# A change to a kernel

A Trainium2 kernel in raw Bass. Each change is traced through the code before it is run; then its result is given, and at the end why.

## The inputs

The reference program's inputs, by name, type and shape:

~~~text
x: float32 [3125, 256]
src: int32 [103125]
dst: int32 [103125]
edge_attr_64: float32 [103125, 64]
edge_type_6: int32 [103125]
edge_weight1: float32 [103125, 1]
node_type_3: int32 [3125]
L0_gnn_Wk: float32 [3, 256, 256]
L0_gnn_bk: float32 [3, 256]
L0_gnn_Wq: float32 [3, 256, 256]
L0_gnn_bq: float32 [3, 256]
L0_gnn_Wv: float32 [3, 256, 256]
L0_gnn_bv: float32 [3, 256]
L0_gnn_Wa: float32 [3, 256, 256]
L0_gnn_ba: float32 [3, 256]
L0_gnn_rel_pri: float32 [6, 4]
L0_gnn_rel_att: float32 [6, 4, 64, 64]
L0_gnn_rel_msg: float32 [6, 4, 64, 64]
L0_gnn_skip: float32 [3]
L0_gnn_ln_g: float32 [3, 256]
L0_gnn_ln_b: float32 [3, 256]
L1_gnn_W_node: float32 [256, 128]
L1_gnn_b_node: float32 [128]
L1_gnn_W_edge: float32 [256, 128]
L1_gnn_b_edge: float32 [128]
L1_gnn_W_mlp: float32 [128, 256]
L1_gnn_b_mlp: float32 [256]
L2_gnn_W1: float32 [320, 256]
L2_gnn_b1: float32 [256]
L2_gnn_W2: float32 [256, 256]
L2_gnn_b2: float32 [256]
L2_gnn_Wg: float32 [320, 256]
L2_gnn_bg: float32 [256]
L2_gnn_gamma: float32 [256]
L2_gnn_beta: float32 [256]
L3_gnn_W1: float32 [256, 256]
L3_gnn_a_src1: float32 [8, 32]
L3_gnn_a_dst1: float32 [8, 32]
L3_gnn_b1: float32 [256]
L3_gnn_W2: float32 [256, 256]
L3_gnn_a_src2: float32 [8, 32]
L3_gnn_a_dst2: float32 [8, 32]
L3_gnn_b2: float32 [256]
~~~

## The kernel

This version passes the check below. Parts that the changes do not touch are left out, as marked.

~~~python
from contextlib import ExitStack
import concourse.bass as bass
from concourse import mybir
F32 = mybir.dt.float32
F32R = mybir.dt.float32r
BF16 = mybir.dt.bfloat16
I32 = mybir.dt.int32
ALU = mybir.AluOpType
ACT = mybir.ActivationFunctionType
AX = mybir.AxisListType
P = 128
D = 256
# ... lines 13 to 15 left out
RELS = 6
# ... lines 17 to 19 left out
U = 3
# ... lines 21 to 33 left out
START = 16
# ... lines 35 to 40 left out
    def turn(self):
        self.eng.sem_clear(self.sem)
        self.n = 0
# ... lines 44 to 49 left out
def gnn(nc, a, out, n_nodes, n_edges):
# ... lines 51 to 56 left out
    GROUPS = NS // U
    TURNS = GROUPS // 2
# ... lines 59 to 114 left out
    iota_row = sb(top, "iota_row", [P, P])
# ... lines 116 to 132 left out
    def prepare():
        with Stage(("consts", "stats_ready", "t_ready", "red_ready", "row_ready", "lo_ready",
# ... lines 135 to 160 left out
            use = st.sb("use", [NS, 2, 2])
# ... lines 162 to 179 left out
            with nc.Block() as block:
# ... lines 181 to 229 left out
                def _(dve):
# ... lines 231 to 240 left out
                    v.tensor_copy(iota_row[:, :], row128_i[:, :])
# ... lines 242 to 416 left out
    def typed_tables():
        with Stage(("masks", "hm", "hT_ps", "hT", "qkv", "kv", "kvT_ps", "kvT", "rel", "rel_a", "rel_v",
                    "weights_ready", "hot", "stored", "link_dve", "zeroed", "b_ready"), ("w_in", "types_in", "b_in", "rel_in", "k_out")) as st:
# ... lines 420 to 425 left out
            DK = D // H0
            rel = st.sb("rel", [P, 2, 2, RELS, DK])
# ... lines 428 to 444 left out
            with nc.Block() as block:
# ... lines 446 to 450 left out
                def _(sp):
# ... lines 452 to 463 left out
                    for h in range(H0):
                        half = slice((h % 2) * 64, (h % 2) * 64 + 64)
                        for n, w in enumerate(("rel_att", "rel_msg")):
                            sp.dma_start(rel[half, n, h // 2, :, :],
# ... lines 468 to 481 left out
                def _(act):
# ... lines 483 to 485 left out
                    def types(b):
                        nc.scalar.copy(hot3[:, :], type_rows[:, ds(b * P, P)]).then_inc(S["hot"], 1)
                    def finish_block(b, ahead):
                        if ahead:
# ... lines 490 to 495 left out
                        for n in range(2):
                            act.wait_ge(S["rel"], START + 4 * b + 2 * n + 1)
# ... lines 498 to 506 left out
                def _(dve):
# ... lines 508 to 525 left out
                    for c in range(2):
                        last = v.tensor_tensor(rel[:, 0, c, :, :], rel[:, 0, c, :, :],
# ... lines 528 to 531 left out
                    link(v.tensor_tensor(mine[:, :, :], type_f[:, :].unsqueeze(2).to_broadcast(wide),
                                         iota_row[:, 0:RELS].unsqueeze(1).to_broadcast(wide), ALU.is_equal))
                    link(v.tensor_scalar(other[:, :, :], mine[:, :, :], -1.0, BIG, ALU.add, ALU.mult))
                    def finish_block(b, ahead):
# ... lines 536 to 538 left out
                        if ahead:
                            mask_turned(b + 1)
                        dve.wait_ge(S["stored"], START + b)
                        for n in range(2):
                            dve.wait_ge(S["rel"], START + 4 * b + 2 * n + 2)
# ... lines 544 to 549 left out
                def _(pe):
# ... lines 551 to 556 left out
                    def finish_block(b, ahead):
                        pe.wait_ge(S["hT"], START + b + 1)
                        pe.wait_ge(S["kvT"], START + b)
                        for lo, hi in ((0, 512), (512, 3 * D)):
# ... lines 561 to 564 left out
                            pe.wait_ge(S["hot"], START + b + 1)
# ... lines 566 to 568 left out
                        if ahead:
# ... lines 570 to 575 left out
                        for n in range(2):
                            for c in range(2):
                                pe.wait_ge(S["rel_v" if c else "rel_a"], START + 2 * b + n)
                                for y in range(2):
                                    half = slice(y * DK, (y + 1) * DK)
                                    last = nc.tensor.matmul(psR[c][:, y * 512:y * 512 + RELS * DK], kvT[half, 2 * n + c, :],
                                                            rel[half, n, c, :, :].rearrange("p r d -> p (r d)"),
                                                            start=True, stop=True)
                                last.then_inc(S["rel"], 1)
# ... lines 585 to 607 left out
    def slot_rows_in(eng, slot, i):
        eng.wait_ge(slot_landed[slot], 16 * SLOTS * (i + 1 + TURNS * group_passes[0]))
# ... lines 610 to 630 left out
    def blocks_of(eng, row, count=1):
        _, values = nc.values_load_multi_w_load_instructions(
            work[0:1, ds(row, count), 2:4], engines=[eng.engine], min_val=0, max_val=NS * NB,
            skip_runtime_bounds_check_because=BOUNDED)
        return [(values[2 * n], values[2 * n + 1]) for n in range(count)]
    def block_number(b):
        return nc.s_assert_within(b, 0, NB - 1, skip_runtime_bounds_check_because=BOUNDED)
    def dst_of(s):
        return dst_rel[:, ds(s * SLOTS + SLOTS, SLOTS)]
    def one_hot(out, rel, columns=None):
        return nc.vector.tensor_tensor(out, rel.unsqueeze(2).to_broadcast([P, SLOTS, P]),
                                       (iota_row[:, :] if columns is None else columns).unsqueeze(1).to_broadcast([P, SLOTS, P]), ALU.is_equal)
    def gather_groups(pool, S, table, idx, rows, stage_idx, freed, lead, read, per_group):
        nc.gpsimd.tensor_copy(stage_idx[:, 0, :], idx[:, 0:U * SLOTS]).then_inc(S["idx_staged"], 1)
        with pool.Fori(0, TURNS) as i:
# ... lines 646 to 666 left out
    def typed_pass():
# ... lines 668 to 670 left out
        WT = 2 * UT * H0
        BACK = WT + T_LANES
        with Stage(("idx_staged", "hotrow", "expanded", "x_hotrow", "x_expanded", "expand_read", "rows_read", "scored",
                    "to_scan_ps", "deltas", "exped", "totalled", "back_ps", "messages", "onehot", "x_onehot", "summed",
# ... lines 675 to 682 left out
            hot = st.sb("hot", [P, UT, SLOTS, P])
            xhot = st.sb("xhot", [P, SLOTS, P])
# ... lines 685 to 697 left out
            rel = st.sb("rel", [P, SLOTS])
# ... lines 699 to 733 left out
            with nc.Block() as block:
                @block.gpsimd
                def _(pool):
# ... lines 737 to 739 left out
                    def group(q, g):
                        pool.wait_ge(S["idx_staged"], START + q + 1)
                        for u in range(UT):
                            slot = UT * g + u
                            pool.wait_ge(S["summed"], START + UT * q + u - 4)
                            hold(pool, held)
                            for j in range(SLOTS):
                                pool.indirect_dma_start(
                                    out=rows[:, slot, j, :], out_offset=None, in_=kv_table,
                                    in_offset=bass.IndirectOffsetOnAxis(ap=stage_idx[:, g, u * SLOTS + j:u * SLOTS + j + 1], axis=0),
                                ).then_inc(typed_landed[slot], 16)
                    PER_TURN = T_SLOTS // UT
                    stage(0, 0)
                    with pool.Fori(0, T_TURNS) as i:
                        for g in range(PER_TURN):
                            q = PER_TURN * i + g
                            group(q, g)
# ... lines 757 to 759 left out
                    group(T_GROUPS, 0)
                @block.sync
                def _(sp):
# ... lines 763 to 803 left out
                    def group(q, first=False):
                        for u in range(UT):
                            s = UT * (q + 1) + u
                            extra_query_rows(s)
                            sp.wait_ge(S["rows_read"], START + s + 1)
                            hold(sp, held)
                            dst_rows(s + UT, u)
                            sp.wait_ge(S["expanded"], START + 2 * s + 2)
                            hold(sp, held)
                            query_rows(s + UT, u)
                            if u == 0:
                                sp.wait_ge(S["totalled"], START + q + 1)
                                hold(sp, held)
                                penalties(q + 1)
                                if not first:
                                    store(q - 1, 1)
                        store(q, 0)
# ... lines 821 to 835 left out
                    group(0, True)
                    with sp.Fori(1, T_GROUPS) as q:
                        group(q)
# ... lines 839 to 853 left out
                def _(dve):
# ... lines 855 to 877 left out
                    def extra_hots(q, u):
# ... lines 879 to 881 left out
                        with dve.If(more):
                            x0, x1 = extras_typed(dve, s + 1)
                            link(v.tensor_scalar(rel[:, :], minus_rel[:, ds(s * SLOTS, SLOTS)], -1.0, None, ALU.mult))
                            with dve.Fori(x0, x1) as x:
# ... lines 886 to 888 left out
                                link(v.tensor_scalar(rel[:, :], rel[:, :], -float(P), None, ALU.add))
                                one_hot(xhot[:, :, :], rel[:, :]).then_inc(S["x_onehot"], 1)
                                dve.wait_ge(S["x_onehot"], START + x + 1)
# ... lines 892 to 911 left out
                    def edge_weights(q):
# ... lines 913 to 924 left out
                        weights = back_view()[:, :, 0:WT]
                        link(v.reciprocal(total[:, :, :], total[:, :, :]))
                        link(v.tensor_tensor(weights, weights, total[:, :, :], ALU.mult))
                    def messages(slot, u):
                        for half in range(2):
                            at = (half * UT + u) * H0
                            values = rows[:, slot, half * HALF:(half + 1) * HALF, D:2 * D].rearrange("p j (h d) -> p j h d", h=H0)
                            last = v.tensor_tensor(values, values, back_view()[:, :, at:at + H0].unsqueeze(3).to_broadcast(
                                [P, HALF, H0, D // H0]), ALU.mult)
                        last.then_inc(S["messages"], 1)
                    def group(q, g, turn, first=False):
                        slot = UT * g
                        ahead_slot = (slot + UT) % T_SLOTS
                        ahead_turn = turn + (slot + UT) // T_SLOTS
                        link.turn()
                        segment_maxima(q)
                        edge_scores(q + 1, 0, ahead_slot, ahead_turn, (0,))
                        if not first:
                            extra_hots(q - 1, 1)
                        segment_totals(q)
                        edge_scores(q + 1, 0, ahead_slot, ahead_turn, (1,))
                        edge_weights(q)
                        messages(slot, 0)
                        extra_hots(q, 0)
                        link(edge_scores(q + 1, 1, ahead_slot + 1, ahead_turn))
                        spread_types(q + 1)
                        messages(slot + 1, 1)
# ... lines 952 to 959 left out
                    group(0, 0, 0, True)
                    with dve.Fori(0, T_TURNS - 1) as i:
                        for g in range(PER_TURN):
                            group(PER_TURN * i + g + 1, (g + 1) % PER_TURN, i + (g + 1) // PER_TURN)
                    for q in range(PER_TURN * (T_TURNS - 1) + 1, T_GROUPS):
                        group(q, q % PER_TURN, q // PER_TURN)
# ... lines 966 to 968 left out
                def _(act):
# ... lines 970 to 981 left out
                    def make_hot(q, u):
# ... lines 983 to 985 left out
                        for j in range(SLOTS):
                            last = nc.scalar.activation(hot[:, u, j, :], iota_row[:, :], ACT.Square,
                                                        bias=minus_rel[:, ds(s * SLOTS + j, 1)])
                        link(last)
                        nc.scalar.activation(hot[:, u, :, :], hot[:, u, :, :], ACT.Relu, bias=ones_col[:, :],
                                             scale=-1.0).then_inc(S["onehot"], 1)
# ... lines 992 to 1027 left out
                    def group(q, first=False):
                        make_extra_hotrows(q + 1, 0)
                        exponentials(q)
                        if not first:
                            take_sums(q - 1, 1)
                        make_extra_hotrows(q + 1, 1)
                        for u in range(UT):
                            make_hot(q, u)
                        for u in range(UT):
                            make_hotrow(q + 2, u, 16 * q + 48)
                        take_sums(q, 0)
# ... lines 1039 to 1043 left out
                    group(0, True)
                    TURN = 1
                    with act.Fori(0, (T_GROUPS - 1) // TURN) as i:
                        for g in range(TURN):
                            group(TURN * i + g + 1)
                    for q in range((T_GROUPS - 1) // TURN * TURN + 1, T_GROUPS):
                        group(q)
                    take_sums(T_GROUPS - 1, 1)
                @block.tensor
                def _(pe):
# ... lines 1054 to 1086 left out
                    def scatter(q, u, slot):
                        s = UT * q + u
                        more = more_of(pe, s + 1)
                        pe.wait_ge(S["messages"], START + s + 1)
                        pe.wait_ge(S["onehot"], START + s + 1)
                        pe.wait_ge(S["opened"], START + s - 1)
                        sum_up(psM[u], hot[:, u, :, :], slot).then_inc(S["summed"], 1)
                        with pe.If(more):
                            x0, x1 = extras_typed(pe, s + 1)
                            pe.wait_ge(S["opened"], START + s + 1)
                            hold(pe, held)
                            with pe.Fori(x0, x1) as x:
                                pe.wait_ge(S["x_onehot"], START + x + 1)
                                pe.wait_ge(S["x_opened"], START + x)
                                sum_up(psM[u], xhot, slot).then_inc(S["x_summed"], 1)
                            pe.wait_ge(S["x_opened"], START + x1)
                            hold(pe, held)
# ... lines 1104 to 1111 left out
                    def turn_back(q):
                        pe.wait_ge(S["totalled"], START + q + 1)
                        pe.wait_ge(S["messages"], START + UT * q)
# ... lines 1115 to 1121 left out
                    def group(q, g, before):
                        turn_scores(q)
                        expand(q + 1, 0)
                        if before is not None:
                            scatter(q - 1, 1, UT * before + 1)
                        turn_back(q)
                        expand(q + 1, 1)
                        scatter(q, 0, UT * g)
# ... lines 1130 to 1133 left out
                    group(0, 0, None)
                    with pe.Fori(0, T_TURNS - 1) as i:
                        for g in range(PER_TURN):
                            group(PER_TURN * i + g + 1, (g + 1) % PER_TURN, g)
                    for q in range(PER_TURN * (T_TURNS - 1) + 1, T_GROUPS):
                        group(q, q % PER_TURN, (q - 1) % PER_TURN)
                    scatter(T_GROUPS - 1, 1, UT * ((T_GROUPS - 1) % PER_TURN) + 1)
    def typed_combine():
        G = H0 * RELS
        with Stage(("flags", "flag_rows", "coefs", "coef_cols", "comb", "hot", "summed", "added", "link_dve", "link_act",
                    "acted"), ("loads", "values", "node_in")) as st:
            S = st.sem
            SIDES = 4
# ... lines 1147 to 1156 left out
            hot = st.sb("hot", [NS, 2, SIDES, P])
# ... lines 1158 to 1160 left out
            with nc.Block() as block:
# ... lines 1162 to 1188 left out
                def _(dve):
# ... lines 1190 to 1238 left out
                    for b in range(NB):
                        if b >= 2:
                            dve.wait_ge(S["summed"], START + b - 1)
                        for side in range(SIDES):
                            last = v.tensor_scalar(hot[:, b % 2, side, :], iota_row[0:NS, :], nodes[:, side, b:b + 1], None, ALU.is_equal)
                        last.then_inc(S["hot"], 1)
# ... lines 1245 to 1252 left out
                def _(pe):
# ... lines 1254 to 1262 left out
                    for b in range(NB):
                        pe.wait_ge(S["hot"], START + b + 1)
                        if b >= 2:
                            pe.wait_ge(S["added"], START + b - 1)
                        for side in range(SIDES):
                            last = nc.tensor.matmul(psM[b % 2][:, 0:SUM_W], hot[:, b % 2, side, :], comb[:, side, :],
# ... lines 1269 to 1273 left out
    def weighted_pass(table):
        with Stage(("idx_staged", "onehot", "x_onehot", "summed", "x_summed", "x_added", "added", "link_dve")) as st:
# ... lines 1276 to 1278 left out
            rel = st.sb("rel", [P, SLOTS])
            hot = st.sb("hot", [P, U, SLOTS, P])
            xhot = st.sb("xhot", [P, SLOTS, P])
            psM = [st.ps(f"psM{n}", [P, 512]) for n in range(2)]
            psZ = st.ps("psZ", [P, 512])
            with nc.Block() as block:
# ... lines 1285 to 1288 left out
                def _(dve):
                    v = nc.vector
                    link = Link(dve, S["link_dve"])
                    def make_hot(s, n):
                        for j in range(SLOTS):
                            last = v.tensor_scalar(hot[:, n, j, :], iota_row[:, :], dst_rel[:, ds(s * SLOTS + SLOTS + j, 1)],
                                                   weight[:, ds(s * SLOTS + j, 1)], ALU.is_equal, ALU.mult)
                        last.then_inc(S["onehot"], 1)
# ... lines 1297 to 1299 left out
                    with dve.Fori(0, TURNS) as i:
                        for n in range(2 * U):
# ... lines 1302 to 1309 left out
                            with dve.If(more):
                                dve.wait_ge(S["added"], START + s + 1)
                                hold(dve, held)
                                link(v.tensor_copy(rel[:, :], dst_of(s)))
                                with dve.Fori(x0, x1) as x:
                                    link.turn()
                                    link(v.tensor_scalar(rel[:, :], rel[:, :], -float(P), None, ALU.add))
                                    for j in range(SLOTS):
                                        last = v.tensor_scalar(xhot[:, j, :], iota_row[:, :], rel[:, j:j + 1],
                                                               weight[:, ds(s * SLOTS + j, 1)], ALU.is_equal, ALU.mult)
                                    last.then_inc(S["x_onehot"], 1)
# ... lines 1321 to 1325 left out
                def _(pe):
# ... lines 1327 to 1330 left out
                    with pe.Fori(0, TURNS) as i:
                        for n in range(2 * U):
                            s = 2 * U * i + n
                            x0, x1, _, more = work_of(pe, s + 1)
                            pe.wait_ge(S["onehot"], START + s + 1)
                            slot_rows_in(pe, n, i)
                            pe.wait_ge(S["added"], START + s - 1)
                            sum_up(psM[n % 2], hot[:, n % U, :, :], n).then_inc(S["summed"], 1)
                            with pe.If(more):
                                with pe.Fori(x0, x1) as x:
                                    pe.wait_ge(S["x_onehot"], START + x + 1)
                                    pe.wait_ge(S["x_added"], START + x)
                                    sum_up(psZ, xhot, n).then_inc(S["x_summed"], 1)
    def edge_mlp_pass():
        with Stage(("onehot", "x_onehot", "pre_ps", "pre", "gate", "rT_ps", "rT", "core", "msg", "summed", "added", "x_summed",
# ... lines 1346 to 1354 left out
            rel = st.sb("rel", [P, SLOTS])
            hot = st.sb("hot", [P, SLOTS, P])
            xhot = st.sb("xhot", [P, SLOTS, P])
# ... lines 1358 to 1371 left out
            with nc.Block() as block:
# ... lines 1373 to 1391 left out
                def _(dve):
                    v = nc.vector
                    link = Link(dve, S["link_dve"])
                    for tile in (table_tile, pre, gate, rT, msg, hot, NODE, psC[0], psC[1]):
# ... lines 1396 to 1400 left out
                    with dve.Fori(0, PAIRS) as i:
                        for u in range(2):
# ... lines 1403 to 1405 left out
                            for k in range(HALF):
# ... lines 1407 to 1424 left out
                                if k == 0:
                                    dve.wait_ge(S["summed"], START + s)
                                    hold(dve, held)
                                    link(v.tensor_copy(rel[:, :], dst_of(s - 1)))
                                    one_hot(hot[:, :, :], rel[:, :]).then_inc(S["onehot"], 1)
                                if k == HALF - 1:
# ... lines 1431 to 1434 left out
                                    with dve.If(more):
                                        with dve.Fori(x0, x1) as x:
                                            link.turn()
                                            link(v.tensor_scalar(rel[:, :], rel[:, :], -float(P), None, ALU.add))
                                            one_hot(xhot[:, :, :], rel[:, :]).then_inc(S["x_onehot"], 1)
# ... lines 1440 to 1473 left out
                def _(pe):
# ... lines 1475 to 1486 left out
                    with pe.Fori(0, PAIRS) as i:
                        for u in range(2):
                            s = 2 * i + u
                            x0, x1, _, more = work_of(pe, s)
                            for k in range(HALF):
# ... lines 1492 to 1518 left out
                                if k == LATE:
                                    pe.wait_ge(S["msg"], START + SLOTS * s + 2 * LATE)
                                    pe.wait_ge(S["onehot"], START + s + 1)
                                    pe.wait_ge(S["added"], START + s)
                                    pe.wait_ge(S["x_added"], START + x0)
                                    sum_up(psM, hot, 1 - u).then_inc(S["summed"], 1)
                                if k == HALF - 1:
                                    with pe.If(more):
                                        with pe.Fori(x0, x1) as x:
                                            pe.wait_ge(S["x_onehot"], START + x + 1)
                                            pe.wait_ge(S["added"], START + s + 1)
                                            pe.wait_ge(S["x_added"], START + x)
                                            sum_up(psM, xhot, 1 - u).then_inc(S["x_summed"], 1)
    def normed(act, out_tile, b, scale=None, bias=None):
        return nc.scalar.activation(out_tile, X[:, block_of(b), :].squeeze(1), ACT.Relu, bias=nmr[:, ds(b, 1)], scale=rstd[:, ds(b, 1)])
    def finish_typed():
        with Stage(("prep", "sk", "tm", "tT_ps", "tT", "trans", "h", "mixed", "var", "std", "norm_ready", "normed",
                    "hot", "affine", "affine_used", "link_dve"), ("w_in",)) as st:
# ... lines 1537 to 1562 left out
            with nc.Block() as block:
# ... lines 1564 to 1574 left out
                def _(act):
# ... lines 1576 to 1578 left out
                    with act.Fori(0, NB) as b:
# ... lines 1580 to 1584 left out
                        nc.scalar.copy(hot3[:, :], type_rows[:, ds(b * P, P)]).then_inc(S["hot"], 1)
# ... lines 1586 to 1591 left out
                    with act.Fori(0, NB) as b:
                        act.wait_ge(S["affine"], START + b)
                        nc.scalar.copy(hot3[:, :], type_rows[:, ds(b * P, P)]).then_inc(S["hot"], 1)
# ... lines 1595 to 1642 left out
                def _(pe):
                    pe.wait_ge(S["w_in"], 16 * 8)
                    with pe.Fori(0, NB) as b:
# ... lines 1646 to 1654 left out
                        pe.wait_ge(S["hot"], START + b + 1)
                        nc.tensor.matmul(psY[:, 0:D], hot3[:, :], ba[:, :], start=False,
                                         stop=True).then_inc(S["trans"], 1)
                    with pe.Fori(0, NB) as b:
                        pe.wait_ge(S["hot"], START + NB + b + 1)
# ... lines 1660 to 1912 left out
    def gat_pass(layer, dst_split):
        with Stage(("idx_staged", "scored", "hotrow", "expanded", "x_hotrow", "x_expanded", "to_scan_ps",
                    "scanned", "back_ps", "diffed", "weights", "messages", "msg_cols", "onehot", "summed", "delta", "factors",
                    "combined", "rows_read", "zeroed", "x_onehot", "x_summed", "x_delta", "x_factors", "x_combined", "link_dve", "link_act"),
# ... lines 1917 to 1922 left out
            hotrow = st.sb("hotrow", [P, U, SLOTS, P], F32R)
            xhotrow = st.sb("xhotrow", [P, SLOTS, P], F32R)
            hot = st.sb("hot", [P, U, SLOTS, P])
            xhot = st.sb("xhot", [P, SLOTS, P])
            msg = st.sb("msg", [P, 2, SLOTS, MSG_W])
            pens = st.sb("pens", [LANES, 2, 2, SUPER], BF16)
            seg = st.sb("seg", [LANES, SUPER])
            et = st.sb("et", [P, SLOTS, U, H3])
            diff = st.sb("diff", [P, 2, SLOTS, U, H3])
            zeros = st.sb("zeros", [P, 2], F32R)
            rel = st.sb("rel", [P, SLOTS])
            absent = st.sb("absent", [P, 1])
            dm = st.sb("dm", [P, H3])
            low = st.sb("low", [P, 2, H3])
            fx = st.sb("fx", [P, 2, H3])
            part = st.sb("part", [P, GAT_W])
            mark = st.sb("mark", [P, 1])
            best = st.sb("best", [P, NB, H3])
            psE = st.ps("psE", [P, 512])
            psX = st.ps("psX", [P, SUPER])
            psU = st.ps("psU", [P, 512])
# ... lines 1944 to 1949 stand in the diff
            def group_view(tile):
                return tile[:, 0:SLOTS * LANES].rearrange("p (j u h) -> p j u h", j=SLOTS, u=U)
            with nc.Block() as block:
                @block.gpsimd
                def _(pool):
                    gather_groups(pool, S, g_table[layer - 1], src_idx, rows, stage_idx, S["messages"], 5, S["scored"], 1)
                @block.sync
                def _(sp):
                    by_super = a["dst_row"].rearrange("(s e) -> s e", e=SUPER)
                    def dst_rows(s, u):
                        sp.dma_start(dst_row[:, u, :], by_super[ds(s, 1), :].squeeze(0).partition_broadcast(P)
                                     ).then_inc(S[f"dst{u}"], 16)
                    def penalties(q, g):
                        for u in range(U):
                            sp.dma_start(pens[u * H3:(u + 1) * H3, g, :, :],
                                         pen_table[ds(U * q + u, 1), 0:2, :].squeeze(0).partition_broadcast(H3)
                                         ).then_inc(S[f"pens{g}"], 16)
                    def group_rows(q):
                        for u in range(U):
                            dst_rows(U * q + u, u)
                    group_rows(0)
# ... lines 1971 to 1976 left out
                    with sp.Fori(0, TURNS - 1) as i:
                        for g in range(2):
                            q = 2 * i + g
                            sp.wait_ge(S["rows_read"], START + q + 2)
                            group_rows(q + 2)
                            sp.wait_ge(S["scanned"], START + q + 2)
                            penalties(q + 3, 1 - g)
                    for u in range(U):
                        sp.wait_ge(S[f"dst{u}"], 16 * GROUPS)
                    sp.wait_ge(S["pens0"], 16 * U * TURNS + 16 * U)
                    sp.wait_ge(S["pens1"], 16 * U * TURNS)
                @block.vector
                def _(dve):
                    v = nc.vector
                    link = Link(dve, S["link_dve"])
                    def edge_scores(i, g):
                        q = 2 * i + g
                        for u in range(U):
                            slot_rows_in(dve, U * g + u, i)
                        dve.wait_ge(S["expanded"], START + U * q + U)
                        link(v.tensor_tensor(et[:, :, :, :], split_view(0),
                                             rows[:, U * g:U * g + U, :, D:GAT_W].rearrange("p u j h -> p j u h"), ALU.add))
                        link(v.tensor_tensor(et[:, :, :, :], split_view(1), et[:, :, :, :], ALU.add))
# ... lines 2000 to 2006 stand in the diff
                        link(v.tensor_scalar(absent[:, :], sums[:, MSG_W - 1:MSG_W], -RAISE, None, ALU.add))
                        v.scalar_tensor_tensor(dm[:, :], found, absent[:, :], best_b, ALU.add, ALU.subtract).then_inc(count, 1)
                        v.scalar_tensor_tensor(best_b, found, absent[:, :], best_b, ALU.add, ALU.max)
                    def add_scaled(sums, b, count):
                        at = NODE[:, ds(b, 1), :].squeeze(1).rearrange("p (h c) -> p h c", h=H3)
                        wide = [P, H3, HW3]
                        v.tensor_tensor(part[:, :].rearrange("p (h c) -> p h c", h=H3),
                                        sums[:, 0:GAT_W].rearrange("p (h c) -> p h c", h=H3),
                                        fx[:, 1, :].unsqueeze(2).to_broadcast(wide), ALU.mult)
                        link(v.tensor_tensor(at, at, fx[:, 0, :].unsqueeze(2).to_broadcast(wide), ALU.mult))
                        v.tensor_tensor(at, at, part[:, :].rearrange("p (h c) -> p h c", h=H3), ALU.add).then_inc(count, 1)
                    def combine(s, n, ahead, ahead_u, block):
# ... lines 2019 to 2025 stand in the diff
                            raise_max(psZ, b, S["x_delta"])
                            dve.wait_ge(S["x_factors"], START + x + 1)
                            add_scaled(psZ, b, S["x_combined"])
                            dve.wait_ge(S["x_combined"], START + x + 1)
                            hold(dve, held)
                        link.turn()
                        with dve.If(more):
                            link(v.tensor_copy(rel[:, :], dst_of(s)))
                            next_block()
                        link.turn()
                        dve.wait_ge(S["summed"], START + s + 1)
                        raise_max(psM[n], block_number(b0), S["delta"])
                        make_hot(ahead, ahead_u)
                        dve.wait_ge(S["factors"], START + s + 1)
                        add_scaled(psM[n], block_number(b0), S["combined"])
                        with dve.If(more):
                            x0, x1 = extras_of(dve, s + 1)
                            with dve.If(more - 1):
                                with dve.Fori(x0, x1 - 1) as x:
                                    link.turn()
# ... lines 2046 to 2050 left out
                    def messages(i, g, u):
                        slot = U * g + u
                        s = 6 * i + slot
                        n = slot % 2
                        dve.wait_ge(S["summed"], START + s - 1)
                        v.tensor_tensor(msg[:, n, :, GAT_W:GAT_W + H3], group_view(psW)[:, :, u, :],
                                        first[:, ds(s * SLOTS, SLOTS)].unsqueeze(2).to_broadcast([P, SLOTS, H3]), ALU.mult)
                        if u == 0:
                            dve.wait_ge(S["weights"], START + 2 * i + g + 1)
                        v.tensor_tensor(
                            msg[:, n, :, 0:GAT_W].rearrange("p j (h c) -> p j h c", h=H3)[:, :, :, 0:HW3 - 1],
                            rows[:, slot, :, 0:D].rearrange("p j (h c) -> p j h c", h=H3),
                            group_view(psU)[:, :, u, :].unsqueeze(3).to_broadcast([P, SLOTS, H3, HW3 - 1]),
                            ALU.mult).then_inc(S["messages"], 1)
                    def segment_maxima(i, g):
                        q = 2 * i + g
                        dve.wait_ge(S[f"pens{g}"], 16 * U * i + 16 * U)
                        dve.wait_ge(S["to_scan_ps"], START + q + 1)
                        hold(dve, held)
                        link(v.tensor_tensor_scan(lanes, pens[:, g, 0, :], lanes, -BIG, ALU.add, ALU.max))
                        v.tensor_tensor_scan(seg[:, ::-1], pens[:, g, 1, ::-1], psX[0:LANES, ::-1], -BIG, ALU.add,
                                             ALU.max).then_inc(S["scanned"], 1)
                    def differences(i, g):
                        q = 2 * i + g
# ... lines 2075 to 2116 stand in the diff
                    def rows_one_hot(out, u, b):
                        flat = out.rearrange("n j p -> n (j p)")
                        link(nc.scalar.activation(flat, dst_row[:, u, :], ACT.Square, bias=minus_node[:, ds(b, 1)]))
                        return nc.scalar.activation(flat, flat, ACT.Relu, bias=ones_col[:, :], scale=-1.0)
                    def make_hotrow(q, u):
                        s = U * q + u
                        (b0, _), = blocks_of(act, s + 1)
                        link.turn()
                        act.wait_ge(S[f"dst{u}"], 16 * q + 16)
                        act.wait_ge(S["expanded"], START + s - 2)
                        hold(act, held)
                        rows_one_hot(hotrow[:, u, :, :], u, block_number(b0)).then_inc(S["hotrow"], 1)
                    def make_extra_hotrows(q):
                        for u in range(U):
                            (b0, more), = blocks_of(act, U * q + u + 1)
                            with act.If(more):
                                x0, x1 = extras_of(act, U * q + u + 1)
                                with act.Fori(x0, x1) as x:
                                    link.turn()
                                    act.wait_ge(S["x_expanded"], START + x)
                                    hold(act, held)
# ... lines 2138 to 2141 left out
                        link.turn()
                        act.wait_ge(delta, turn)
                        nc.scalar.activation(low[:, 0, :], dm[:, :], ACT.Relu)
                        link(nc.scalar.activation(low[:, 1, :], dm[:, :], ACT.Relu, scale=-1.0))
                        nc.scalar.activation(fx[:, :, :], low[:, :, :], ACT.Exp, scale=-1.0).then_inc(count, 1)
                    def make_factors(s):
                        (_, more), = blocks_of(act, s + 1)
                        factors(S["delta"], START + s + 1, S["factors"])
                        with act.If(more):
                            x0, x1 = extras_of(act, s + 1)
                            with act.Fori(x0, x1) as x:
                                factors(S["x_delta"], START + x + 1, S["x_factors"])
                    def message_columns(i, g, u):
                        slot = U * g + u
                        s = 6 * i + slot
                        act.wait_ge(S["combined"], START + s - 1)
                        hold(act, held)
                        nc.scalar.activation(msg[:, slot % 2, :, MSG_W - 1], first[:, ds(s * SLOTS, SLOTS)], ACT.Copy, scale=RAISE)
                        nc.scalar.activation(
                            msg[:, slot % 2, :, 0:GAT_W].rearrange("p j (h c) -> p j h c", h=H3)[:, :, :, HW3 - 1],
                            diff[:, g, :, u, :], ACT.Exp).then_inc(S["msg_cols"], 1)
# ... lines 2163 to 2168 stand in the diff
                        s = 6 * i + U * g
                        message_columns(i, g, 0)
                        message_columns(i, g, 1)
                        make_factors(s)
                        if ahead:
                            make_hotrow(q + 2, 0)
                        message_columns(i, g, 2)
# ... lines 2176 to 2186 stand in the diff
                        for u in range(U):
                            make_hotrow(q, u)
                        make_extra_hotrows(q)
                    weights(0, 0)
                    with act.Fori(0, TURNS - 1) as i:
                        for g in range(2):
                            group(i, g, True)
                    for g in range(2):
                        group(TURNS - 1, g, False, g == 1)
                @block.tensor
                def _(pe):
                    def expand(q, u):
                        s = U * q + u
                        (b0, more), = blocks_of(pe, s + 1)
                        def bring(onehots, b, fresh):
                            for j in range(SLOTS):
                                at = (j * U + u) * 2 * H3
                                last = nc.tensor.matmul(psE[:, at:at + 2 * H3], onehots[:, j, :],
                                                        dst_split[:, ds(b, 1), :, :].rearrange("p b n h -> p (b n h)"), start=(fresh and j == 0),
                                                        stop=True, skip_group_check=True)
                            return last
# ... lines 2208 to 2223 left out
                    def scatter(s, u, n):
                        pe.wait_ge(S["messages"], START + s + 1)
                        pe.wait_ge(S["msg_cols"], START + s + 1)
                        pe.wait_ge(S["onehot"], START + s + 1)
                        pe.wait_ge(S["combined"], START + s - 1)
                        sum_up(psM[n], hot[:, u, :, :], n).then_inc(S["summed"], 1)
                    def scatter_extra(s, n):
                        (_, more), = blocks_of(pe, s + 1)
                        with pe.If(more):
                            x0, x1 = extras_of(pe, s + 1)
                            with pe.Fori(x0, x1) as x:
                                pe.wait_ge(S["x_onehot"], START + x + 1)
                                pe.wait_ge(S["x_combined"], START + x)
                                sum_up(psZ, xhot, n).then_inc(S["x_summed"], 1)
                    def turn_scores(q):
                        pe.wait_ge(S["scored"], START + q + 1)
                        for j in range(SLOTS):
                            last = nc.tensor.transpose(psX[0:LANES, j * P:(j + 1) * P],
                                                       et[:, j, :, :].rearrange("p u h -> p (u h)"), ident[:, :])
                        last.then_inc(S["to_scan_ps"], 1)
                    def turn_back(q):
                        pe.wait_ge(S["scanned"], START + q + 1)
                        hold(pe, held)
                        for j in range(SLOTS):
                            last = nc.tensor.transpose(psW[:, j * LANES:(j + 1) * LANES], seg[:, j * P:(j + 1) * P],
                                                       ident[0:LANES, 0:LANES])
                        last.then_inc(S["back_ps"], 1)
                    def group(i, g, next_scores, next_rows):
# ... lines 2252 to 2265 stand in the diff
                                expand(q + 2, u)
                    pe.wait_ge(S["zeroed"], START + 1)
                    for u in range(U):
                        expand(0, u)
                    turn_scores(0)
                    turn_back(0)
                    for u in range(U):
                        expand(1, u)
                    with pe.Fori(0, TURNS - 1) as i:
                        for g in range(2):
                            group(i, g, True, True)
                    group(TURNS - 1, 0, True, False)
                    group(TURNS - 1, 1, False, False)
    def gat_normalise(layer, last_layer):
        with Stage(("link_dve", "done"), ("w_in", "stored")) as st:
            S = st.sem
            bb = st.sb("bb", [P, D])
            inv = st.sb("inv", [P, NB, H3])
            heads = head_sums()
            by_head = X[:, :, :].rearrange("p b (h c) -> p b h c", h=H3)
# ... lines 2286 to 2385 left out
~~~

## The check

Each version is built for the chip and then run in the instruction-level simulator with its race detector on. The run must end, and the outputs must be finite and agree with the reference within bounds. A version can fail by a data race, a semaphore race, a deadlock, NaN or inf, wrong values, a read of memory that it has not written, or a refusal by the build. The simulator fills memory that was never written with NaN and refuses most reads of bytes that still belong to an earlier tile. The race detector takes semaphore waits and drains, with what follows from them, as order. Queue order serves between TensorE's matmuls and transposes, except in the row-tile case below; on another engine it does not order a compute instruction's write after an earlier compute instruction's read, whatever the distance. It also counts as data races, when nothing orders them, two engines on one PSUM bank and 32-partition quadrant, reads included; two matmuls from different row tiles of one tiling mode into one bank and quadrant; and two Pool instructions in which different Q7 cores both read or both write the same 16 partitions, the cores being counted from each operand's start partition. A wait on an engine's compute instruction covers its earlier compute instructions. Most reads of SBUF or PSUM bytes last written under another tensor's name are refused, padding included.

## Change 1, to the kernel above

~~~diff
--- before.py
+++ after.py
@@ -1944,6 +1944,7 @@
             psW = st.ps("psW", [P, 512])
             psM = [st.ps(f"psM{n}", [P, 512]) for n in range(2)]
             psZ = st.ps("psZ", [P, 512])
+            columns = psU[:, 512 - P:512]
             lanes = psX[0:LANES, :]
             def split_view(n):
                 return psE[:, 0:SLOTS * U * 2 * H3].rearrange("p (j u n h) -> p j u n h", j=SLOTS, u=U, n=2)[:, :, :, n, :]
@@ -2000,7 +2001,7 @@
                         v.scalar_tensor_tensor(et[:, :, :, :], et[:, :, :, :], 0.2, et[:, :, :, :], ALU.mult,
                                                ALU.max).then_inc(S["scored"], 1)
                     def make_hot(s, u):
-                        one_hot(hot[:, u, :, :], dst_of(s)).then_inc(S["onehot"], 1)
+                        one_hot(hot[:, u, :, :], dst_of(s), columns).then_inc(S["onehot"], 1)
                     def raise_max(sums, b, count):
                         best_b = best[:, ds(b, 1), :].squeeze(1)
                         found = sums[:, GAT_W:GAT_W + H3]
@@ -2019,7 +2020,7 @@
                         b0, more = block
                         def next_block():
                             link(v.tensor_scalar(rel[:, :], rel[:, :], -float(P), None, ALU.add))
-                            one_hot(xhot[:, :, :], rel[:, :]).then_inc(S["x_onehot"], 1)
+                            one_hot(xhot[:, :, :], rel[:, :], columns).then_inc(S["x_onehot"], 1)
                         def take_extra(x, x0):
                             b = block_number(b0 + 1 + x - x0)
                             dve.wait_ge(S["x_summed"], START + x + 1)
@@ -2075,42 +2076,40 @@
                         dve.wait_ge(S["back_ps"], START + q + 1)
                         hold(dve, held)
                         v.tensor_tensor(diff[:, g, :, :, :], et[:, :, :, :], group_view(psW), ALU.subtract).then_inc(S["diffed"], 1)
-                    def first_half(i, g, ahead):
+                    def early_messages(i, g):
+                        messages(i, g, 0)
+                        messages(i, g, 1)
+                    def group(i, g, ahead, blocks):
                         s = 6 * i + U * g
                         link.turn()
-                        messages(i, g, 0)
-                        blocks = blocks_of(dve, s + 1, U)
                         if ahead:
                             dve.wait_ge(S["diffed"], START + 2 * i + g + 1)
                             edge_scores(i + g, 1 - g)
-                        messages(i, g, 1)
                         combine(s, g % 2, s + U, 0, blocks[0])
                         messages(i, g, 2)
-                        return blocks
-                    def second_half(i, g, ahead, blocks):
-                        s = 6 * i + U * g
                         if ahead:
                             segment_maxima(i + g, 1 - g)
                         combine(s + 1, (g + 1) % 2, s + U + 1, 1, blocks[1])
                         if ahead:
                             differences(i + g, 1 - g)
                         combine(s + 2, g % 2, s + U + 2, 2, blocks[2])
+                        if ahead:
+                            early_messages(i + g, 1 - g)
                     v.memset(NODE[:, :, :], 0.0)
                     v.memset(best[:, :, :], -BIG)
                     v.memset(zeros[:, :].bitcast(F32), 0.0).then_inc(S["zeroed"], 1)
+                    link(v.tensor_copy(columns, iota_row[:, :]))
                     for u in range(U):
                         make_hot(u, u)
                     edge_scores(0, 0)
                     segment_maxima(0, 0)
                     differences(0, 0)
+                    early_messages(0, 0)
                     with dve.Fori(0, TURNS - 1) as i:
                         for g in range(2):
-                            blocks = first_half(i, g, True)
-                            second_half(i, g, True, blocks)
-                    blocks = first_half(TURNS - 1, 0, True)
-                    second_half(TURNS - 1, 0, True, blocks)
-                    blocks = first_half(TURNS - 1, 1, False)
-                    second_half(TURNS - 1, 1, False, blocks)
+                            group(i, g, True, blocks_of(dve, 6 * i + U * g + 1, U))
+                    group(TURNS - 1, 0, True, blocks_of(dve, 6 * TURNS - 5, U))
+                    group(TURNS - 1, 1, False, blocks_of(dve, 6 * TURNS - 2, U))
                 @block.scalar
                 def _(act):
                     link = Link(act, S["link_act"])
@@ -2163,6 +2162,7 @@
                     def weights(i, g):
                         act.wait_ge(S["diffed"], START + 2 * i + g + 1)
                         hold(act, held)
+                        act.wait_ge(S["onehot"], START + 6 * i + U * g + U)
                         nc.scalar.activation(group_view(psU), diff[:, g, :, :, :], ACT.Exp).then_inc(S["weights"], 1)
                     def group(i, g, ahead, last=False):
                         q = 2 * i + g
@@ -2176,11 +2176,11 @@
                         if ahead:
                             make_hotrow(q + 2, 1)
                         make_factors(s + 1)
-                        if not last:
-                            weights(i + g, 1 - g)
                         if ahead:
                             make_hotrow(q + 2, 2)
                         make_factors(s + 2)
+                        if not last:
+                            weights(i + g, 1 - g)
                         if ahead:
                             make_extra_hotrows(q + 2)
                     for q in range(2):
@@ -2252,14 +2252,14 @@
                         q = 2 * i + g
                         s = 6 * i + U * g
                         scatter(s, 0, g % 2)
-                        scatter_extra(s, g % 2)
+                        scatter(s + 1, 1, (g + 1) % 2)
                         if next_scores:
                             turn_scores(q + 1)
-                        scatter(s + 1, 1, (g + 1) % 2)
-                        scatter_extra(s + 1, (g + 1) % 2)
+                        scatter_extra(s, g % 2)
                         scatter(s + 2, 2, g % 2)
                         if next_scores:
                             turn_back(q + 1)
+                        scatter_extra(s + 1, (g + 1) % 2)
                         scatter_extra(s + 2, g % 2)
                         if next_rows:
                             for u in range(U):
~~~

### Trace

1. The hunks in order.
 - `columns = psU[:, 512 - P:512]` names columns 384 to 511 of the psU bank.
 - `make_hot` and `next_block` read `columns` instead of `iota_row`.
 - DVE's two half functions become one `group`. Messages 0 and 1 of group q+1 are issued at the end of group q, and `blocks_of` becomes an argument.
 - A `tensor_copy` fills `columns`, and `early_messages(0, 0)` joins the prologue.
 - ACT's `weights` gains a wait on `onehot` and moves behind `make_factors(s + 2)`.
 - PE issues scatter s+1 before `turn_scores`. Extras of s come after it, and extras of s+1 after `turn_back`.

2. Do the bytes of `columns` overlap the weights in psU? `group_view` uses columns 0 to SLOTS\*LANES. The psE view needs SLOTS\*U\*2\*H3 within 512, so SLOTS\*LANES is at most 256. Column 384 lies beyond that. psU is one fp32 bank and the change adds no bank.

3. Legality and first write. `link(v.tensor_copy(columns, iota_row[:, :]))` is a 4-byte VectorE write to PSUM, which is allowed. It is linked before the first `make_hot`, so the read after the write has its wait. The one-hot's other input is `dst_rel` or `rel`, both in SBUF. The Trainium skill's PSUM page allows one PSUM tensor input per VectorE instruction, and there is exactly one. The values are fp32 integers, so `is_equal` is exact.

4. Can ACT's write to psU meet a DVE read of the same bank? The PSUM page makes this a matter of bank and quadrant, so reads of `columns` count even at distinct columns.
 - Before the write: `weights` for group q+1 waits `onehot` at START+3(q+1)+3. DVE issues 3 one-hots first, then three per group, so after group q's third combine the count is 3+3(q+1), which is equal. For q=0 that is START+6.
 - In the loop, `weights(i, 1)` waits START+6i+6 and `weights(i+1, 0)` waits START+6i+9. These match groups 2i and 2i+1. The last, `weights(TURNS-1, 1)`, waits START+6\*TURNS, and DVE has made 3+3(2\*TURNS-1) = 6\*TURNS.
 - The old psU readers, `messages(q, 0..2)`, precede that one-hot on DVE and are covered by the same wait.

5. Does `next_block` for later extras read `columns` after that one-hot? It can: the `If(more - 1)` loop follows `make_hot`. Lines 2046 to 2050 are left out, but each x's delta comes from `take_extra`, whose `x_summed` wait needs that x's `x_onehot`. ACT's `make_factors(s + 2)` runs `factors(S["x_delta"], START + x + 1, ...)` for every x up to x1. The last `x_delta` increment is a DVE instruction behind the last possible `next_block`, and a wait on it covers earlier ones. The moved `weights` stands behind this call, so the suspicion closes.

6. After the write: in `early_messages(q+1)`, `messages` with u=0 waits `weights` at START+q+2 before its psU read. The first multiply reads psW only. All later `columns` reads follow that wait on DVE. For group 0, `weights(0, 0)` waits `onehot` START+3 and `diffed` START+1, and DVE's next psU access waits `weights` START+1.

7. Is msg[:, n] overwritten early? Message s+3 shares its half with s+1, and message s+4 with s+2.
 - Their `summed` waits are START+s+2 and START+s+3, so the main scatters are done.
 - The extra scatters `sum_up(psZ, xhot, n)` read msg too. DVE combines s+1 and s+2, with their `x_summed` waits, precede both early messages. Message s+2 follows combine s.
 - ACT's column writes for s+2, s+3 and s+4 come after `make_factors` of s, s+1 and s+2, which wait each `x_delta`. PE's delay of the extras is therefore respected on both writers.

8. psW: `turn_back(q+1)` overwrites it. PE first passes scatter s+2, which waits `messages` START+s+3, so all three messages of q have read psW. DVE reads the new contents after `back_ps` and before early messages. The next turn-back must wait for a later scan, which DVE issues after its message reads. No unordered pair appears.

9. diff, et and hot.
 - `edge_scores(q+1)` still waits `diffed` START+q+1 before overwriting et, and `turn_scores(q)` had finished before that.
 - diff half 1-g was last read by ACT for group q-1. Those columns are covered by the `summed` waits of that group's scatters, and its weights by earlier waits.
 - `make_hot(s+3, 0)` overwrites hot[:, 0] after `summed` START+s+1.
 - xhot is rewritten for s+1 only after combine s has seen all its extras' `x_summed`.

10. Does the new order deadlock? Follow group q.
 - PE scatters s and s+1 need messages made early and `combined` START+s-1 and START+s, all from group q-1, and columns from ACT's first two calls.
 - `turn_scores(q+1)` needs `scored`, which DVE issues before combine s.
 - PE then does extras of s, which combine s awaits. ACT's `make_factors(s)` stands behind only columns 0 and 1.
 - Scatter s+2 needs message s+2 and `combined` START+s+1, both issued before combine s+1.
 - `segment_maxima(q+1)` needs the scores already turned, and `turn_back` needs that scan. Extras of s+1 follow, and combine s+1 awaits them. DVE's first `next_block` for s+1 comes after the scan, which does not need it.
 - Differences, extras of s+2 and combine s+2 follow, then `weights(q+1)`, which needs nothing of PE's `expand(q+2)`.
 - `make_hotrow(q+2, 2)` waits `expanded` START+3q+6, reached in the previous group.
 - Extra hotrows of q+2 follow `weights`. PE's expand waits for them, and DVE needs that expand only in group q+1.

11. Prologue and end. ACT's `make_extra_hotrows(1)` can need PE's `expand(1)`, which needs `turn_back(0)` and so `segment_maxima(0)`. DVE issues this before blocking on `weights`. Messages 0 and 1 wait `summed` at START-1 and START. Block rows 6\*TURNS-5 and 6\*TURNS-2 equal s+1 for s = 6\*TURNS-6 and 6\*TURNS-3. The last group issues no early messages, and their total stays three per group.

12. Gathers and link. Messages of group q-1 plus two of q are issued before `edge_scores(q+1)` wants its rows, which is more than before. The body of `gather_groups` is left out, but the message order by s is unchanged. Each `link.turn()` still opens the group, and neither messages nor differences use link, so early messages leave no pending link increment.

13. Weighing: no fault was found in the printed lines. The riskiest access is ACT's `weights` write into the psU bank beside DVE's extra one-hot reads. It is closed by `factors(S["x_delta"], START + x + 1, S["x_factors"])` ahead of the moved call, with the `onehot` wait for the ordinary reads. The version is expected to pass; the residual risk lies in left-out lines.

Verdict before the run: it passes the check (chance of passing: 87 in 100).

### Result

The version passed the check. It also gave the right result on a Trainium2 chip.

## Why change 1 passed

A near version failed with a data race:

~~~text
PsumBankConflict: PSUM bank conflict (core 0): DVE READ(st17_psU) and the earlier Activation WRITE(st17_psU) both use PSUM bank 3, partitions 0-31, and nothing orders them: the earlier instruction is Activation instruction #3790 and engine DVE is only synchronized with Activation instructions through #3789.
Prior Instruction I-14091 : ACT Activation out=[dt.float32@st17_psU_set:[[512, 128], [1, 192]]] in=[dt.float32@st17_diff_set+192:[[384, 128], [1, 192]], 0, 1, 0] func=ActivationFunctionType.Exp  update:S[st17_weights]++1
[cut]
~~~

From that version to this one:

~~~diff
--- before.py
+++ after.py
@@ -2082,4 +2082,5 @@
                     def group(i, g, ahead, blocks):
                         s = 6 * i + U * g
+                        link.turn()
                         if ahead:
                             dve.wait_ge(S["diffed"], START + 2 * i + g + 1)
@@ -2162,4 +2163,5 @@
                         act.wait_ge(S["diffed"], START + 2 * i + g + 1)
                         hold(act, held)
+                        act.wait_ge(S["onehot"], START + 6 * i + U * g + U)
                         nc.scalar.activation(group_view(psU), diff[:, g, :, :, :], ACT.Exp).then_inc(S["weights"], 1)
                     def group(i, g, ahead, last=False):
@@ -2175,9 +2177,9 @@
                             make_hotrow(q + 2, 1)
                         make_factors(s + 1)
-                        if not last:
-                            weights(i + g, 1 - g)
                         if ahead:
                             make_hotrow(q + 2, 2)
                         make_factors(s + 2)
+                        if not last:
+                            weights(i + g, 1 - g)
                         if ahead:
                             make_extra_hotrows(q + 2)
~~~

The risk lies in bank 3. The change puts `columns` in `psU`, so every one-hot on DVE now reads the bank that ACT's `weights` writes. The disjoint columns (weights 0 to 191, `columns` 384 to 511) do not help: the check and the PSUM page of the Trainium skill both go by bank and quadrant.

In the near version `weights(i + g, 1 - g)` ran after `make_factors(s + 1)` with no wait on `onehot`. Its `diffed` wait covers DVE only up to `differences`. DVE's `combine(s + 2, ...)` comes next and reads `columns`, before `early_messages` waits for `weights`. The message names this write: 192 columns of `st17_psU`, read from `st17_diff_set+192`, so the g = 1 half. It does not print DVE's read, which is likely a one-hot of that combine.

Two edits order the pair. `act.wait_ge(S["onehot"], START + 6 * i + U * g + U)` covers the last ordinary one-hot; `S["delta"]` alone would not, because `raise_max` comes before `make_hot`. The move behind `make_factors(s + 2)` covers later `next_block` reads, through the wait on each `x_delta`. DVE's next reads of the bank follow its wait on `weights`.

The trace in hindsight. The forecast was right. Steps 4 to 6 decided it. Recounted: `weights` for group q+1 waits `onehot` at START+3q+6, and DVE has made 3+3(q+1) by the end of group q; the last call waits START+6\*TURNS, equal to 3+3(2\*TURNS-1). Step 5 rests partly on the left-out loop of extras, though the printed `x_summed` and `x_delta` waits carry it. Step 12 rests on the left-out body of `gather_groups`; the pass settles that doubt for the tested input. The near run confirms the bank rule for the ordinary or extra reads, without saying which. The versions with only one of the two ordering edits were not run.

To carry over. When a constant operand is moved into a PSUM bank that another engine writes, find the last read of it before each such write, conditional reads included, and the wait that covers it, then the wait before the next read. Disjoint columns do not separate two engines in one bank and quadrant.
